# Normalized pointwise network with Strassen-Winograd matmuls and sorted state-space scans

A Trainium2 kernel in Tile, and a series of changes to it. Each change is traced through the code, then its result is given.

The kernel keeps half of a 1024 x 4096 image in SBUF and puts it through normalized pointwise layers; `run` walks over pairs of 512-column blocks, and `multiply` forms seven Strassen-Winograd products per group on TensorE. `b_sets` builds the operand sets in `bsets`, five steps during the previous pair's last units (for the first pair, up front) and four as `late`, while `put` and `add` move PSUM banks into SBUF. With `fine=True` each product is two half units, so a group is 14 half units and a pair 28. The `WX` phase adds a convolution pipeline (`ready`, `due`, `due2`, `due3`) drained by `follow`, and the `WR` phase interleaves its half units with a gathered and scattered chunk scan. Tile sets the semaphores and gives out the slots, while `tc.manual_schedule` leaves the named engines in written order.

## The inputs

The reference program's inputs, by name, type and shape:

~~~text
x: float32 [1, 1024, 64, 64]
L0_conv_log_A: float32 [64]
L0_conv_dt_w: float32 [1, 64]
L0_conv_dt_b: float32 [1]
L0_conv_ln_w: float32 [64, 64]
L0_conv_ln_b: float32 [64, 64]
L1_conv_weight: float32 [1024, 1024]
L1_conv_bias: float32 [1024, 1]
L2_conv_in_proj_w: float32 [3072, 1024]
L2_conv_in_proj_b: float32 [3072]
L2_conv_dw_w: float32 [1024, 1, 3]
L2_conv_dw_b: float32 [1024]
L2_conv_dbc_w: float32 [34, 1024]
L2_conv_dbc_b: float32 [34]
L2_conv_A_log: float32 [2, 8]
L2_conv_Dparam: float32 [2]
L2_conv_mobius: float32 [2, 4]
L2_conv_out_proj_w: float32 [1024, 1024]
L2_conv_out_proj_b: float32 [1024]
L3_conv_weight: float32 [1024, 1024]
L3_conv_bias: float32 [1024, 1]
~~~

## The kernel

This version passes the check below. Parts that the changes do not touch are left out, as marked.

~~~python
from contextlib import ExitStack
import numpy as np
import concourse.bass as bass
import concourse.tile as tile
from concourse import mybir
from concourse._compat import with_exitstack
F32 = mybir.dt.float32
BF16 = mybir.dt.bfloat16
I32 = mybir.dt.int32
AF = mybir.ActivationFunctionType
ALU = mybir.AluOpType
AX = mybir.AxisListType
PSUM = bass.MemoryType.PSUM
DRAM = bass.MemoryType.DRAM
P = 128
C = 1024
HW = 64
N = HW * HW
CT = C // P
NB = 8
FB = N // NB
TPB = FB // P
NT = N // P
R = FB // HW
HEADS, S, DH = 2, 8, 512
NF = 1 + 2 * S
OI = 3 * C // P
FAR = 1e30
LC = P // HEADS
LT = LC - S
NK = -(-N // LT)
NF2 = 3 * HEADS * S
HS = HEADS * S
BW = 64 + NF2
MW = 66
NSPEC = HEADS * S + 1
W1, WX, WR, WG, WO, W3 = range(6)
NW = 3
KH = CT // 2
OG = 2
NG = KH // OG
NP = NB // 2
QB = FB // 2
QO = OG * P
SIDES = {"P1": (0, "b11"), "P2": (1, "b21"), "P6": (4, "t2"), "P7": (5, "t3"), "P5": (3, "t1"),
         "P4": (2, "t4"), "P3": (6, "b22")}
ORDER_A = ["P1", "P2", "P6", "P7", "P5", "P4", "P3"]
ORDER_B = ["P1", "P3", "P2", "P6", "P7", "P5", "P4"]
HN = N // 2
T0 = HN // P
TR = HW // 2
TW = HW // T0
CH = 2
NPIECE = T0 // 4
_PAR = [("b1", CT), ("bin", OI), ("dww", 3 * CT), ("dwb", CT), ("bout", CT), ("b3", CT),
        ("logA", 2), ("lnw", NT), ("lnb", NT), ("dtw", T0), ("dtb", 1),
        ("Alog", S), ("D", 1), ("mob", 4 * HEADS), ("dbcb", HEADS * NF)]
_CST = [("ident", P), ("fold", LC), ("same", P), ("upto", LC), ("far", LC), ("eye", LC), ("eye8", S),
# ... lines 59 to 66 left out
PAR, NPAR = _columns(_PAR)
CST, NCST = _columns(_CST)
@with_exitstack
def tile_net(ctx: ExitStack, tc: tile.TileContext, x, par_d, cst_d, w_d, w2_d, dbcw_d, out):
    nc = tc.nc
    const = ctx.enter_context(tc.tile_pool(name="const", bufs=1))
    psum = ctx.enter_context(tc.tile_pool(name="psum", bufs=2, space=PSUM))
    gemm = [None]
    def ps_tp(name):
        return psum.tile([P, FB], F32, tag="tp", name=name)
    dram = ctx.enter_context(tc.tile_pool(name="dram", bufs=1, space=DRAM))
    def ps_tile(tag, bufs, name):
        pool = psum if tag == "tp" else phase[0]
        return pool.tile([P, FB], F32, tag=tag, bufs=bufs, name=name)
    x0_d, x1_d, x2_d = (dram.tile([C, N], F32, name=f"x{i}_d") for i in range(3))
    s_d = [[[dram.tile([P, KH * OG * P], F32, name=f"s{m}_{g}_{i}_d") for i in range(4)]
            for g in range(NG)] for m in range(NW)]
    s2_d = {m: dram.tile([7, 7, P, 2 * QO], F32, name=f"s2_{m}_d") for m in (WG, WO, W3)}
    res_d = dram.tile([C, N], F32, name="res_d")
    tok_d = dram.tile([HEADS * N + NSPEC, DH + NF2], F32, name="tok_d")
    y_d = dram.tile([HEADS * N + P * NK, DH], F32, name="y_d")
    perm_d = dram.tile([HEADS * N, 1], I32, name="perm_d")
    cst = const.tile([P, NCST], F32, name="cst")
    nc.sync.dma_start(cst, cst_d)
    par = const.tile([P, NPAR], F32, name="par")
    nc.sync.dma_start(par, par_d)
    ident = cst[:, CST["ident"]]
    def pcol(name, i, rows=P):
        at = PAR[name].start + i
        return par[:rows, at : at + 1]
    X = [None] * NB
    places = [2, 3, 0, 1]
    def load(nb, d):
        at = places.pop(0)
        places.append(at)
        X[nb] = image[:, :, at * FB : (at + 1) * FB]
        nc.sync.dma_start(X[nb], d[:, nb * FB : (nb + 1) * FB].rearrange("(ct p) n -> p ct n", p=P))
    def save(nb, d):
        nc.scalar.dma_start(d[:, nb * FB : (nb + 1) * FB].rearrange("(ct p) n -> p ct n", p=P), X[nb])
    small = ctx.enter_context(tc.tile_pool(name="small", bufs=2))
    images = ExitStack()
    xpool = images.enter_context(tc.tile_pool(name="xres", bufs=1))
    image = xpool.tile([P, CT, HN], F32, name="image")
    E_ = mybir.EngineType
    stats = const.tile([P, CT, NB, 6], F32, name="stats")
    def take_stats(nb, ct):
        return nc.vector.bn_stats(stats[:, ct, nb, :], X[nb][:, ct, :])
    eps5 = const.tile([P, 1], F32, name="eps5")
    nc.vector.memset(eps5, 1e-5)
    exp_ln = nc.scalar.preload_act_table_set("natural_log_exp_and_others")
    def finish_of(steps):
        while True:
            try:
                next(steps)
            except StopIteration as stop:
                return stop.value
    def rsqrt(v, n, name, rows=P):
        r = small.tile([P, CT], F32, tag="rs_r", name=f"{name}_r")[:rows, :n]
        t = small.tile([P, CT], F32, tag="rs_t", name=f"{name}_t")[:rows, :n]
# ... lines 126 to 132 left out
    def moments(name, ct0=0, n=CT):
        mv = small.tile([P, 2, CT], F32, tag="gn_mv", name=f"{name}_mv")
        for ct in range(n):
            nc.vector.bn_aggr(mv[:, :, ct], stats[:, ct0 + ct].rearrange("p a b -> p (a b)"))
        return mv[:, 0, :n], mv[:, 1, :n]
    def group_norm(name):
        return finish_of(norm_steps(name, *moments(name)))
    def norm_steps(name, mean, var, n=CT, layernorm=False):
        def tile_(what):
            return small.tile([P, CT], F32, tag=f"gn_{what}", name=f"{name}_{what}")[:, :n]
# ... lines 143 to 163 left out
    src = const.tile([P, NK], I32, name="src")
    dst_ = const.tile([P, NK], I32, name="dst")
    nc.vector.tensor_copy(src, cst[:, CST["from"]].to_broadcast([P, NK]))
    nc.vector.tensor_copy(dst_, cst[:, CST["to"]])
    diag = const.tile([P, LC], F32, name="diag")
    nc.vector.tensor_scalar(diag, cst[:, CST["eye"]], pcol("D", 0), None, ALU.mult)
    with tc.tile_pool(name="spec", bufs=1) as sp:
        rows = sp.tile([NSPEC, DH + NF2], F32, name="spec")
# ... lines 172 to 174 left out
    lines = [const.tile([HEADS * NT, 2, P], F32, name=f"lines{i}") for i in range(2)]
    turned_ = [const.tile([P, 2, HEADS * NT], F32, name=f"turned{i}") for i in range(2)]
    swap = [const.tile([P, 2, P // 2], F32, name=f"swap{i}") for i in range(2)]
    order_i = const.tile([HEADS * NT, P], I32, name="order_i")
    nc.gpsimd.iota(order_i, pattern=[[1, P]], base=0, channel_multiplier=P)
    def make_scores():
        gx, gy = cst[:, CST["gx"]], cst[:, CST["gy"]]
        m4 = par[:, PAR["mob"]].rearrange("p (h i) -> p h i", h=HEADS)
        det = small.tile([P, 2, HEADS], F32, tag="mb_det", name="mb_det")
        for i in range(2):
            nc.vector.tensor_tensor(det[:, i], m4[:, :, i], m4[:, :, 3 - i], ALU.mult)
        dd = small.tile([P, HEADS], F32, tag="mb_d", name="mb_d")
# ... lines 187 to 190 left out
        ms = small.tile([P, HEADS, 4], F32, tag="mb_ms", name="mb_ms")
        nc.vector.tensor_tensor(ms, m4, rs.unsqueeze(2).to_broadcast([P, HEADS, 4]), ALU.mult)
        def t(name):
            return small.tile([P, HEADS, NT], F32, tag=f"mb_{name}", name=f"mb_{name}", bufs=1)
        def tt(out, a, b, op):
            nc.vector.tensor_tensor(out, a, b, op)
        def m(i):
            return ms[:, :, i : i + 1].to_broadcast([P, HEADS, NT])
# ... lines 199 to 231 left out
            def two(x):
                v = x.rearrange("p (u s l) -> p u s l", s=2, l=2 ** bit)
                return v[:, :, 0], v[:, :, 1]
# ... lines 235 to 241 left out
            def like(x):
                return x.rearrange("p (u l) -> p u l", l=2 ** bit)
# ... lines 244 to 254 left out
        def negate(v):
            eng.tensor_scalar(v, v, -1.0, None, ALU.mult)
# ... lines 257 to 302 left out
    def sort_on(quiet, n=2):
        for _ in range(n):
            was = coming[0]
            if was is None or (was == "compare" and not quiet):
                return
            coming[0] = next(order, None)
            if "turn" in (was, coming[0]):
                return
    def pause(n, first=None):
        yield first
        for _ in range(n - 1):
            yield
    def sum_weights(m, pool, dma, parts=2, lag=(0, 0)):
        half = KH * OG * P // parts
        for g, at in ((g, slice(i * half, (i + 1) * half)) for g in range(NG) for i in range(parts)):
            def t(name, src=None):
                w = pool.tile([P, half], F32, tag=f"s_{name}", name=f"s{m}_{g}_{name}_{at.start}", bufs=1)
                if src is not None:
                    dma.dma_start(w, src)
                return w
            a = [t(f"a{i}", w_d[m, g, i][:, at]) for i in range(4)]
            yield from pause(1 + lag[0])
            s3 = t("s3")
            nc.gpsimd.tensor_tensor(s3, a[0], a[2], ALU.subtract)
            nc.gpsimd.tensor_tensor(a[2], a[2], a[3], ALU.add)
            nc.gpsimd.tensor_tensor(a[0], a[2], a[0], ALU.subtract)
            nc.gpsimd.tensor_tensor(a[1], a[1], a[0], ALU.subtract)
            yield from pause(1 + lag[1], True)
            for d, w in zip(s_d[m][g], (a[2], a[0], s3, a[1])):
                dma.dma_start(d[:, at], w)
            yield
    def sum_weights2(m, pool, dma, width=P, lag=(0, 0)):
        eng = nc.gpsimd
        def sub(out, a, b):
            eng.tensor_tensor(out, a, b, ALU.subtract)
        for c in range(2 * QO // width):
            at = slice(c * width, (c + 1) * width)
            w = pool.tile([P, 7, 4, width], F32, tag="s2", name=f"s2_{m}_{c}", bufs=1)
            for i, block in ((0, 0), (1, 1), (2, 3), (5, 2)):
                dma.dma_start(w[:, i], w2_d[m - NW, 4 * block : 4 * block + 4, :, at].rearrange("j p e -> p j e"))
            yield from pause(1 + lag[0])
            eng.tensor_tensor(w[:, 3], w[:, 5], w[:, 2], ALU.add)
            sub(w[:, 5], w[:, 0], w[:, 5])
            sub(w[:, 4], w[:, 3], w[:, 0])
            sub(w[:, 6], w[:, 1], w[:, 4])
            yield from pause(1 + lag[1], True)
            for j, block in enumerate((0, 1, 3)):
                dma.dma_start(s2_d[m][3:, j, :, at].rearrange("i p e -> p i e"), w[:, 3:, block])
            a11, a12, a21, a22 = (w[:, :, j] for j in range(4))
            eng.tensor_tensor(a22, a21, a22, ALU.add)
            sub(a21, a11, a21)
            sub(a11, a22, a11)
            sub(a12, a12, a11)
            yield from pause(1 + lag[1], True)
            for j, v in ((3, a22), (4, a11), (5, a21), (6, a12)):
                dma.dma_start(s2_d[m][:, j, :, at].rearrange("i p e -> p i e"), v)
            yield
    mean0 = const.tile([P, CT], F32, name="mean0")
    sum0 = const.tile([P, CT, 2 * NPIECE], F32, name="sum0")
    sq0 = const.tile([P, CT, 2 * NPIECE], F32, name="sq0")
    with tc.issue_after(exp_ln.ins), tc.tile_pool(name="l0x", bufs=2) as lx, \
            tc.tile_pool(name="l0x2", bufs=1) as lx2, \
            tc.tile_pool(name="wsum0", bufs=1, side="right") as wsum0, \
            tc.tile_pool(name="l0", bufs=2) as l0, tc.tile_pool(name="ps0", bufs=2, space=PSUM) as ps0, \
            tc.manual_schedule(engines={E_.DVE, E_.Activation, E_.Pool, E_.PE, E_.SP}):
        NU, NI = CT // CH * 2, CT // CH * 2 * NPIECE
        low = {}
        def half(u):
            c, h = divmod(u, 2)
            return image[:, c * CH : (c + 1) * CH, :] if h else low[c]
        def bring(u):
            c, h = divmod(u, 2)
            if h == 0:
                low[c] = (lx if c in (1, 2) else lx2).tile([P, CH, HN], F32, tag="low", name=f"low{c}")
            nc.sync.dma_start(half(u), x[c * CH * P : (c + 1) * CH * P, h * HN : (h + 1) * HN].rearrange(
                "(ct p) n -> p ct n", p=P))
        def keep(c):
            return nc.sync.dma_start(x0_d[c * CH * P : (c + 1) * CH * P, :HN].rearrange(
                "(ct p) n -> p ct n", p=P), low[c])
        for u in (0, 1, 2, 3, 4, 5, 7):
            bring(u)
        negA0 = const.tile([P, 2], F32, name="negA0")
        nc.scalar.activation(negA0, par[:, PAR["logA"]], AF.Exp)
        nc.vector.tensor_scalar_mul(negA0, negA0, -1.0)
        negA = const.tile([P, S], F32, name="negA")
        nc.scalar.activation(negA, par[:, PAR["Alog"]], AF.Exp)
        nc.vector.tensor_scalar_mul(negA, negA, -1.0)
        dtm = l0.tile([P, T0, P], F32, name="dtm", bufs=1)
        for t in range(T0):
            nc.gpsimd.tensor_scalar(dtm[:, t, :], cst[:, CST["row"]], pcol("dtw", t), None, ALU.mult)
        carry = l0.tile([P, 2, T0], F32, name="carry", bufs=1)
        nc.vector.memset(sum0, 0.0)
        nc.vector.memset(sq0, 0.0)
        nmean0 = l0.tile([P, CT], F32, name="nmean0", bufs=1)
# ... lines 397 to 410 left out
        def normalize(n):
# ... lines 412 to 414 left out
            xn[n] = l0.tile([P, 2, TR, HW // 4], F32, tag=f"xn{k}", name=f"xn{n}")
            part = half(u)[:, k, :].rearrange("p (r a g w) -> p a g r w", r=TR, a=2, g=2)[:, q]
            nc.scalar.activation(xn[n], part, AF.Identity, bias=bias[:, k : k + 1], scale=scale[:, k : k + 1])
        def tile_in(u, t, k):
            v = xn[4 * u + CH * (t // 8) + k].rearrange("p g r w -> p (g r w)")
            return v.rearrange("p (g b j) -> p g j b", g=2, j=4)[:, t // 4 % 2, t % 4]
        def turn_in(i, share):
            u, g = divmod(i, NPIECE)
            XT[i] = l0.tile([P, 4, CH * P], F32, tag="xt", name=f"xt{i}", bufs=10)
# ... lines 424 to 437 left out
        def row_dt(i):
            u, g = divmod(i, NPIECE)
            if g == 0:
                PD[u] = ps0.tile([P, FB], F32, tag="pd", name=f"pd{u}")
# ... lines 442 to 444 left out
        def decay(u, step):
            if step == 0:
                e = l0.tile([P, CH * P], F32, tag="e", name=f"e{u}", bufs=1)
                m = l0.tile([P, CH * P], F32, tag="m", name=f"m{u}", bufs=1)
# ... lines 449 to 457 left out
            else:
                A[u] = ps0.tile([P, FB], F32, tag="a", name=f"a{u}")
# ... lines 460 to 473 left out
        def turn_back(i):
            PB[i] = []
            for k in range(CH):
                pb = ps0.tile([P, 4, P], F32, tag="pb", name=f"pb{i}_{k}")
# ... lines 478 to 489 left out
        def squares(u, j, g=None):
# ... lines 491 to 493 left out
            junk = l0.tile([P, HN // 2], BF16, tag="junk", name=f"junk{u}_{j}_{g}", bufs=1)
# ... lines 495 to 502 left out
        LEAD = 7
# ... lines 504 to 582 left out
        mean1 = const.tile([P, CT], F32, name="mean1")
        var1 = const.tile([P, CT], F32, name="var1")
        off = l0.tile([P, CT], F32, name="off", bufs=1)
# ... lines 586 to 594 left out
    wpool = one_step.enter_context(tc.tile_pool(name="wts", bufs=5, reuse_waits="tile"))
    gemm.append(one_step.enter_context(tc.tile_pool(name="gemm", bufs=2, space=PSUM)))
    bpool = one_step.enter_context(tc.tile_pool(name="bsets", bufs=KH, reuse_waits="tile"))
    turn_ = [0]
    def b_tile(name, k, pair):
        return bpool.tile([P, FB], F32, tag=name, name=f"{name}_{pair}_{k}")
    def b_sets(B, make, first=False, eng=None):
        def plain(name, row, col):
            B[name] = []
            for k in range(KH):
                t = b_tile(name, k, B["name"])
                make(t, row * KH + k, col)
                B[name].append(t)
        def comb(name, one, two, ks, eng):
            if name not in B:
                B[name] = [b_tile(name, k, B["name"]) for k in range(KH)]
            for k in ks:
                eng.tensor_tensor(B[name][k], B[one][k], B[two][k], ALU.subtract)
        slow = nc.vector if first else eng or nc.gpsimd
        plain("b21", 1, 0)
        yield
        plain("b11", 0, 0)
        yield
        plain("b22", 1, 1)
        yield
        plain("t1", 0, 1)
        comb("t1", "t1", "b11", range(KH), nc.vector)
        yield
        comb("t2", "b22", "t1", range(KH), slow)
        yield
        for name, one, two in (("t3", "t2", "b11"), ("t4", "b21", "t2")):
            for ks in ((0, 1), (2, 3)):
                comb(name, one, two, ks, eng or nc.gpsimd)
                yield
    def weights(m, g, i):
        w = wpool.tile([P, KH, OG * P], F32, tag="w", name=f"w{m}_{g}_{i}")
# ... lines 631 to 634 left out
    def multiply(m, B, put, add, fine=False):
        for g in range(NG):
            one, two = ("A", "B") if turn_[0] == 0 else ("B", "A")
            turn_[0] ^= 1
            def banks(tag, what):
                return [gemm[-1].tile([P, FB], F32, tag=tag, name=f"mm{what}_{m}_{B['name']}_{g}_{i}")
                        for i in range(OG)]
            def product(to, i, name, fresh):
                w = weights(m, g, i)
                for o in range(OG):
                    for k in range(KH):
                        nc.tensor.matmul(to[o], w[:, k, o * P : (o + 1) * P], B[name][k],
                                         start=(fresh and k == 0), stop=(k == KH - 1),
                                         skip_group_check=True)
                    if fine and o == 0:
                        yield True
            def out(fn, row, col, ps):
                for o in range(OG):
                    fn(row * KH + g * OG + o, col, ps[o])
            b = banks(two, 2)
            yield from product(b, 1, "b21", True)
            out(put, 0, 0, b)
            yield
            a = banks(one, 1)
            yield from product(a, 0, "b11", True)
            out(add, 0, 0, a)
            yield
            b = banks(two, 3)
            yield from product(b, 6, "b22", True)
            out(put, 0, 1, b)
            yield
            yield from product(a, 4, "t2", False)
            out(put, 1, 0, a)
            yield
            b = banks(two, 7)
            yield from product(b, 5, "t3", True)
            out(put, 1, 1, b)
            yield
            yield from product(a, 3, "t1", False)
            out(add, 0, 1, a)
            out(add, 1, 1, a)
            yield
            yield from product(b, 2, "t4", False)
            out(add, 1, 0, b)
            yield
    def run(pairs, mats, make, put, add, before=None, after=None, last_eng=None, fine=False, tell=False):
        def sets(i):
            B = {"name": f"{mats[0]}_{pairs[i]}"}
            def steps():
                if before is not None:
                    before(pairs[i])
                yield from b_sets(B, lambda t, ct, col: make(t, ct, 2 * pairs[i] + col), first=(i == 0),
                                  eng=last_eng if i == len(pairs) - 1 else None)
            return B, steps()
        B, steps = sets(0)
        for _ in range(5):
            next(steps)
        for i, pair in enumerate(pairs):
            late = steps
            nxt, steps = sets(i + 1) if i + 1 < len(pairs) else (None, iter(()))
            left = 7 * NG * len(mats)
            for m in mats:
                for half in multiply(m, B, lambda o, c, ps: put(m, o, 2 * pair + c, ps),
                                     lambda o, c, ps: add(m, o, 2 * pair + c, ps), fine):
                    if half:
                        yield True
                        continue
                    if tell:
                        yield False
                    left -= 1
                    next(steps if left < 5 else late, None)
                    yield
            if after is not None:
                after(pair)
            B = nxt
    def normed(norm):
        scale, bias = norm
        def make(t, ct, nb, eng=[0]):
            sc, bi = scale[:, ct : ct + 1], bias[:, ct : ct + 1]
            nc.scalar.activation(t, X[nb][:, ct, :], AF.Identity, bias=bi, scale=sc)
        return make
    def pointwise(name, m, bias_name, order, src, dst):
        norm = finish_of(norm_steps(f"gn{name}", mean1, var1))
        def before(pair):
            for nb in (2 * pair, 2 * pair + 1):
                if X[nb] is None:
                    load(nb, src)
        def put(m, o, nb, ps):
            part = X[nb][:, o, :]
            nc.vector.scalar_tensor_tensor(part, ps, pcol(bias_name, o), part, ALU.add, ALU.add)
        def add(m, o, nb, ps):
            part = X[nb][:, o, :]
            nc.vector.tensor_tensor(part, ps, part, ALU.add)
            take_stats(nb, o)
        def after(pair):
            for nb in (2 * pair, 2 * pair + 1):
                save(nb, dst)
        yield from run(order, [m], normed(norm), put, add, before, after)
    sum_pool = tc.tile_pool(name="sums", bufs=1, side="right")
    sum1 = sum_pool.__enter__()
    def forget(pairs):
        for pair in pairs:
            X[2 * pair] = X[2 * pair + 1] = None
    EARLY, LATE = [0, 1], [2, 3]
    forget(EARLY)
    order = sort_work()
    coming[0] = next(order)
    sums = (busy for f in (sum_weights(WR, sum1, nc.scalar, lag=(1, 1)),
                               sum_weights2(WG, sum1, nc.scalar, lag=(1, 1))) for busy in f)
    with tc.manual_schedule(engines={E_.DVE, E_.PE, E_.Pool, E_.Activation}):
        for i, _ in enumerate(pointwise("l1", W1, "b1", [3, 2] + EARLY, x0_d, x1_d)):
            busy = next(sums, None) if i % 14 < 13 else None
            sort_on(not busy and 3 < i % 14 < 13)
        for _ in sums:
            pass
    sum_pool.__exit__(None, None, None)
    norm2 = group_norm("gn2")
    def before2(pair):
        for nb in (2 * pair, 2 * pair + 1):
            if X[nb] is None:
                load(nb, x1_d)
    with tc.tile_pool(name="l2a", bufs=2) as pa, tc.tile_pool(name="l2a2", bufs=1) as pa2, \
            tc.tile_pool(name="ps2a", bufs=1, space=PSUM) as psa:
        NV = P + HEADS * NF
        both = pa.tile([P, CT, NV], F32, name="both", bufs=1)
        row = pa2.tile([P, 2 * TPB + 1, HEADS, NF2], F32, name="row", bufs=1)
        carry = pa.tile([P, CT, 2], F32, name="carry", bufs=1)
        end = pa.tile([P, CT], F32, name="end", bufs=1)
        xs, done, accs = {}, {}, {}
        dbcb = par[:, PAR["dbcb"]]
        def tok_rows(t0, q, n, c0, h):
            return tok_d[h * N + t0 : h * N + t0 + q * P, c0 : c0 + n].rearrange("(q p) c -> p q c", p=P)
        def conv(o, nb):
# ... lines 768 to 770 left out
            cv = psa.tile([P, FB], F32, tag="cv", name=f"cvp{n}", bufs=2)
            if side == 1:
                nc.vector.tensor_copy(carry[:, o, :], xo[:, 2 * FB :])
            at = side * FB
            nc.scalar.activation(cv, xo[:, at : at + FB], AF.Identity, bias=pcol("dwb", o),
                                 scale=pcol("dww", 3 * o))
            for t in (1, 2):
                nc.vector.scalar_tensor_tensor(cv, xo[:, at + t : at + t + FB], pcol("dww", 3 * o + t), cv,
                                               ALU.mult, ALU.add)
            if nb == NB - 1:
                e = end[:, o : o + 1]
                nc.vector.tensor_scalar(e, xo[:, 2 * FB : 2 * FB + 1], pcol("dww", 3 * o), pcol("dwb", o),
                                        ALU.mult, ALU.add)
                nc.vector.scalar_tensor_tensor(e, xo[:, 2 * FB + 1 :], pcol("dww", 3 * o + 1), e,
                                               ALU.mult, ALU.add)
            return o, nb, cv
        def turn(o, nb, cv):
# ... lines 788 to 791 left out
            xt = pa.tile([P, TPB, NV], F32, tag="xt", name=f"l2xt{n}", bufs=3)
            for q0 in (0, 2):
                pt = ps_tp(f"l2pt{n}_{q0}")[:, : 2 * NV]
                for q in range(2):
                    nc.tensor.matmul(pt[:, q * NV : (q + 1) * NV], cv[:, (q0 + q) * P : (q0 + q + 1) * P],
                                     both[:, o, :], start=True, stop=True)
                nc.scalar.copy(xt[:, q0 : q0 + 2, :].rearrange("p q c -> p (q c)"), pt)
            if pair not in accs:
                accs[pair] = pa.tile([P, 2 * TPB + 1, HEADS * NF], F32, tag="acc", name=f"acc{pair}", bufs=2)
# ... lines 801 to 810 left out
        def put2a(m, o, nb, ps):
            pair, side = divmod(nb, 2)
            if side == 0:
                xs[o] = pa.tile([P, 2 + 2 * FB], F32, tag="xs", name=f"xs{o}_{pair}", bufs=4)
# ... lines 815 to 819 left out
        CONVS = 2
# ... lines 821 to 833 left out
        def follow():
            made = [conv(*c) for c in due]
            for c in due3:
                turn(*c)
            due3[:] = due2
            due2[:] = []
            for o, nb, ps in made:
                cv = pa.tile([P, FB], F32, tag="cv", name=f"cv{o}_{nb}", bufs=4)
                nc.scalar.activation(cv, ps, AF.Silu)
                due2.append((o, nb, cv))
            due[:] = ready[:CONVS]
            del ready[:CONVS]
        def finish(pair):
            n = 2 * TPB
            yield
            acc = accs[pair].rearrange("p b (h f) -> p b h f", h=HEADS)
            if pair == NP - 1:
                nc.vector.memset(acc[:, n], 0.0)
                nc.scalar.activation(end, end, AF.Silu)
                pe = ps_tp("end_pt")
                nc.tensor.transpose(pe[:CT, :P], end, ident)
                et = pa.tile([CT, P], F32, name="end_t", bufs=1)
                nc.scalar.copy(et, pe[:CT, :P])
                for h in range(HEADS):
                    nc.sync.dma_start(tok_d[h * N + N - 1 : h * N + N, :DH].rearrange("a (b c) -> (a b) c", c=P),
                                      et[h * KH : (h + 1) * KH, :])
                pz = ps_tp("end_dbc")
                for o in range(CT):
                    nc.tensor.matmul(pz[:1, : HEADS * NF], end[:, o : o + 1], both[:, o, P:], start=(o == 0), stop=(o == CT - 1))
                nc.vector.tensor_tensor(accs[pair][:1, n], pz[:1, : HEADS * NF], dbcb[:1], ALU.add)
                n += 1
            def t(name):
                w = pa.tile([P, 2 * TPB + 1, HEADS], F32, tag=f"sp_{name}", name=f"sp_{name}{pair}", bufs=1)
                return w[:, :n]
            f = acc[:, :n]
            v, m, e, u, d = t("v"), t("m"), t("e"), t("u"), t("d")
            nc.vector.tensor_copy(v, f[:, :, :, 0])
            nc.vector.tensor_scalar(m, v, 0.0, None, ALU.max)
            nc.scalar.activation(e, v, AF.Abs)
            nc.scalar.activation(e, e, AF.Exp, scale=-1.0)
            nc.vector.tensor_scalar(u, e, 1.0, None, ALU.add)
            nc.vector.tensor_scalar(d, u, -1.0, None, ALU.add)
            nc.vector.tensor_tensor(d, e, d, ALU.subtract)
            nc.vector.reciprocal(v, u)
            nc.vector.tensor_tensor(d, d, v, ALU.mult)
            nc.scalar.activation(u, u, AF.Ln)
            nc.vector.tensor_tensor(u, u, d, ALU.add)
            nc.vector.tensor_tensor(u, u, m, ALU.add)
            nc.vector.tensor_copy(row[:, :n, :, HS], u)
            t0 = pair * 2 * FB - 1
            for h in range(HEADS):
                nc.vector.tensor_tensor(row[:, :n, h, h * S : (h + 1) * S], f[:, :, h, 1 : 1 + S],
                                        u[:, :, h].unsqueeze(2).to_broadcast([P, n, S]), ALU.mult)
                c0 = (2 * HEADS + h) * S
                nc.vector.tensor_copy(row[:, :n, h, c0 : c0 + S], f[:, :, h, 1 + S :])
                if pair == 0:
                    nc.sync.dma_start(tok_d[h * N : h * N + P - 1, DH:], row[1:, 0, h, :])
                    nc.sync.dma_start(tok_rows(t0 + P, 2 * TPB - 1, NF2, DH, h), row[:, 1 : 2 * TPB, h, :])
                else:
                    nc.sync.dma_start(tok_rows(t0, 2 * TPB, NF2, DH, h), row[:, : 2 * TPB, h, :])
                if n > 2 * TPB:
                    nc.sync.dma_start(tok_d[h * N + N - 1 : h * N + N, DH:], row[:1, 2 * TPB, h, :])
        forget(LATE)
        with tc.manual_schedule(engines={E_.DVE, E_.PE, E_.Pool, E_.Activation}):
            nc.sync.dma_start(both[:, :, P:], dbcw_d)
            nc.gpsimd.tensor_copy(both[:, :, :P], ident.unsqueeze(1).to_broadcast([P, CT, P]))
            nc.gpsimd.memset(row, 0.0)
            ends, i = iter(()), -1
            for half in run(EARLY + LATE, [WX], normed(norm2), put2a, add2a, before2,
                            last_eng=nc.vector, fine=True, tell=True):
                if half:
                    if due3:
                        turn(*due3.pop(0))
                elif half is False:
                    follow()
                if half is not None:
                    continue
                i += 1
                if i > 14 and i % 14 == 4:
                    ends = finish(i // 14 - 1)
                next(ends, None)
                sort_on(3 < i % 14 < 13 or i > 44)
            while coming[0] is not None:
                sort_on(True)
            while ready or due or due2 or due3:
                follow()
            for _ in finish(NP - 1):
                pass
    with tc.tile_pool(name="l2r", bufs=9) as prg, tc.tile_pool(name="l2g", bufs=5) as pgat, tc.tile_pool(name="l2b", bufs=2) as pb, tc.tile_pool(name="l2h", bufs=1) as ph, \
            tc.tile_pool(name="ps2b", bufs=1, space=PSUM) as psb:
        G2 = [ph.tile([P, P], F32, name=f"G{i}") for i in range(2)]
        B2 = [(ph.tile([MW, P], F32, name=f"bts{i}"), ph.tile([MW, S, LC], F32, name=f"cd{i}"))
              for i in range(2)]
        for g in (*G2, *B2[0], *B2[1]):
            nc.gpsimd.memset(g, 0.0)
        eye8 = cst[: HEADS * S, CST["eye8"]]
        turn = cst[:, CST["ident"].start : CST["fold"].stop]
        part, silus = {}, []
        def put2b(m, o, nb, ps):
            part[o, nb] = prg.tile([P, FB], F32, tag="rg", name=f"rg{o}_{nb}")
            nc.scalar.copy(part[o, nb], ps)
        def add2b(m, o, nb, ps):
            r = part.pop((o, nb))
            nc.vector.tensor_tensor(r, ps, r, ALU.add)
            silus.append((o, nb, r))
        def activate(n):
            for o, nb, r in silus[:n]:
                nc.scalar.activation(r, r, AF.Silu, bias=pcol("bin", CT + o))
            for o, nb, r in silus[:n]:
                nc.sync.dma_start(res_d[o * P : (o + 1) * P, nb * FB : (nb + 1) * FB], r)
            del silus[:n]
        rows, decay_, steps_ = {}, {}, {}
        def gather(k):
            rows[k] = g = pgat.tile([P, DH + NF2], F32, tag="g", name=f"g{k}")
            nc.gpsimd.indirect_dma_start(
                out=g[:, :], out_offset=None, in_=tok_d[:, :],
                in_offset=bass.IndirectOffsetOnAxis(ap=src[:, k : k + 1], axis=0),
            )
        def step_sums(k):
            steps_[k] = ds = pb.tile([P, LC], F32, tag="ds", name=f"ds{k}")
            nc.scalar.activation(ds, cst[:, CST["upto"]], AF.Identity, scale=rows[k][:, DH + HS : DH + HS + 1])
        def turn_rows(k):
            pr = ps_tp(f"pr{k}")
            R, BC, D = pr[:, :LC], pr[:BW, LC : LC + P + LC], pr[:, 2 * LC + P : 3 * LC + P]
            nc.tensor.matmul(BC, rows[k][:, DH + NF2 - BW :], turn, start=True, stop=True)
            nc.tensor.matmul(R, cst[:, CST["same"]], steps_.pop(k), start=True, stop=True)
            return R, BC, D
        def spread_decay(k, R, BC, D):
            bts, cd = B2[k % 2]
            cts = pb.tile([HS, LC], F32, tag="cts", name=f"cts{k}")
# ... lines 964 to 967 left out
            cj = pb.tile([P, 1], F32, tag="cj", name=f"cj{k}")
            nc.vector.scalar_tensor_tensor(D, R, 1.0, cst[:, CST["eye"]], ALU.mult, ALU.mult,
                                           accum_out=cj)
            nc.vector.scalar_tensor_tensor(D, R, cj, cst[:, CST["far"]], ALU.subtract, ALU.max)
            E = decay_[k] = pb.tile([P, S, LC], F32, tag="E", name=f"E{k}")
            nc.vector.tensor_tensor(E, D.unsqueeze(1).to_broadcast([P, S, LC]),
                                    negA.unsqueeze(2).to_broadcast([P, S, LC]), ALU.mult)
        def cross(k):
            bts, cd = B2[k % 2]
            pg = psb.tile([P, FB], F32, tag="g", name=f"pg{k}")
            nc.tensor.matmul(pg, bts, cd.rearrange("p s t -> p (s t)"), start=True, stop=True)
            return pg
        def weigh(k, pg):
            E = decay_.pop(k)
            Ef = E.rearrange("p s t -> p (s t)")
            nc.vector.tensor_tensor(Ef, Ef, pg, ALU.mult)
            K = pg[:, :LC]
# ... lines 985 to 988 left out
        def apply(k):
            py = psb.tile([P, FB], F32, tag="y", name=f"py{k}")
            nc.tensor.matmul(py, G2[k % 2], rows.pop(k)[:, :DH], start=True, stop=True)
            if k + 1 < NK:
                for h in range(HEADS):
                    nc.scalar.copy(rows[k + 1][h * LC : h * LC + S, :DH], py[h * LC : h * LC + S])
            y = pb.tile([P, DH], F32, tag="y", name=f"y{k}")
            nc.scalar.copy(y, py)
            return y
        def scatter(k, y):
            nc.gpsimd.indirect_dma_start(
                out=y_d[:, :], out_offset=bass.IndirectOffsetOnAxis(ap=dst_[:, k : k + 1], axis=0),
                in_=y[:, :], in_offset=None,
            )
        forget(EARLY)
        units = run(LATE + EARLY, [WR], normed(norm2), put2b, add2b, before2, fine=True)
        total, first, given = NP * 2 * NG * 7, 11, 0
        sums = (None for m in (WO, W3) for _ in sum_weights2(m, ph, nc.sync, 64))
        def next_units(upto):
            nonlocal given
            if given < upto:
                given += 1
                next(units, None)
        pgs = {}
        with tc.manual_schedule(engines={E_.DVE, E_.PE, E_.Pool, E_.Activation}):
            while given < first:
                next_units(first)
            for k in range(4):
                gather(k)
            step_sums(0)
            for k in range(-1, NK + 1):
                upto = first + (k + 2) * (total - first) // (NK + 2)
                turned = turn_rows(k + 1) if k + 1 < NK else None
                if k > 0:
                    weigh(k - 1, pgs.pop(k - 1))
                if turned is not None:
                    spread_decay(k + 1, *turned)
                if k + 2 < NK:
                    step_sums(k + 2)
                next_units(upto)
                y = apply(k - 1) if k > 0 else None
                if 0 <= k < NK:
                    pgs[k] = cross(k)
                if k + 1 < NK:
                    nc.scalar.activation(decay_[k + 1], decay_[k + 1], AF.Exp)
                if y is not None:
                    scatter(k - 1, y)
                if 3 < k + 4 < NK:
                    gather(k + 4)
                next_units(upto)
                next(sums, None)
                if len(silus) > 4 or k > NK - 4:
                    activate(4)
            while given < total:
                next_units(total)
            next(units, None)
            while silus:
                activate(4)
            for _ in sums:
                pass
    one_step.close()
    images.close()
    wq = ctx.enter_context(tc.tile_pool(name="wq", bufs=10, reuse_waits="tile"))
    xq = ctx.enter_context(tc.tile_pool(name="xq", bufs=4, reuse_waits="tile"))
    bq = ctx.enter_context(tc.tile_pool(name="bq", bufs=13, reuse_waits="tile"))
    tq = ctx.enter_context(tc.tile_pool(name="tq", bufs=2, reuse_waits="tile"))
    yq = ctx.enter_context(tc.tile_pool(name="yq", bufs=2, reuse_waits="tile"))
    pq = ctx.enter_context(tc.tile_pool(name="pq", bufs=2, space=PSUM))
    JOB, HALVES = 49, {"C": (0, 0), "Q": (1, 1), "V": (1, 0)}
    def two_steps(jobs, norm, src_d):
# ... lines 1059 to 1062 left out
        def then(slot, f):
            at.setdefault(slot, []).append(f)
        def tile_of(j, name):
            if (j, name) not in held:
                held[j, name] = bq.tile([P, KH, FB], F32, tag="b", name=f"q{name}_{jobs[j][1]}_{jobs[j][2]}")
            return held[j, name]
        def piece(t, row, col):
            return t[:, 2 * row : 2 * row + 2, col * QB : (col + 1) * QB]
        def rows_of(d, row, nb, k0=0, n=KH):
            r0 = (row * KH + k0) * P
            return d[r0 : r0 + n * P, nb * FB : (nb + 1) * FB].rearrange("(k p) n -> p k n", p=P)
        def fetch(d, pair, row, col, key):
            held[key] = t = xq.tile([P, KH, FB], F32, tag="x", name="x" + "_".join(map(str, key)))
            nc.scalar.dma_start(t, rows_of(d, row, 2 * pair + col))
        def less(eng, to, a, b):
            eng.tensor_tensor(to, a, b, ALU.subtract)
        def fill(j, name, row, col, k):
            ct = row * KH + k
            nc.scalar.activation(tile_of(j, name)[:, k], held[j, "x", name][:, k], AF.Identity,
                                 bias=norm[1][:, ct : ct + 1], scale=norm[0][:, ct : ct + 1])
        def comb(j, to, a, b, k):
            less(nc.vector, tile_of(j, to)[:, k], tile_of(j, a)[:, k], tile_of(j, b)[:, k])
        def inner_sum(j, name, i):
# ... lines 1086 to 1090 left out
            inner[j, name, t] = tq.tile([P, 2, QB], F32, tag=t, name=f"{t}_{name}_{jobs[j][1]}_{jobs[j][2]}")
# ... lines 1092 to 1107 left out
        def load_y(j, name, row, col):
            held[j, "y", name] = t = yq.tile([P, TPB, DH], F32, tag="y", name=f"yq{jobs[j][2]}_{name}")
# ... lines 1110 to 1112 left out
        def quarter_stats(t, row, nb, k):
            nc.vector.bn_stats(stats[:, row * KH + k, nb, :], t[:, k])
# ... lines 1115 to 1119 left out
            def on(slot, f, *a):
                then(s0 + slot, lambda: f(*a))
# ... lines 1122 to 1137 left out
            def alias(to, old):
                held[j, to] = tile_of(j, old)
# ... lines 1140 to 1145 left out
            def add_in(eng, to, a, row, col):
                x, y = piece(tile_of(j, to), row, col), piece(tile_of(j, a), row, col)
                eng.tensor_tensor(x, x, y, ALU.add)
# ... lines 1149 to 1165 left out
                def hand_over():
                    for new, old in (("b11", "C"), ("b21", "V"), ("b12", "Z"), ("b22", "Q")):
                        held[j + 1, new] = tile_of(j, old)
# ... lines 1169 to 1202 left out
                def take_image(name=name, nb=nb, row=row, k=0):
                    nc.gpsimd.dma_start(tile_of(j, name)[:, k : k + 2], rows_of(x1_d, row, nb, k, 2), accum_op=ALU.add)
                def keep(name=name, nb=nb, row=row):
                    nc.scalar.dma_start(rows_of(x2_d, row, nb), tile_of(j, name))
# ... lines 1207 to 1233 left out
        def product(j, outer, name):
            _, m, pair = jobs[j]
            (a, block), (b, operand) = SIDES[outer], SIDES[name]
            w = wq.tile([P, 2, QO], F32, tag="w", name=f"wq{m}_{pair}_{outer}{name}")
            if a < 3 and b < 3:
                d = w2_d[m - NW, 4 * (0, 1, 3)[a] + (0, 1, 3)[b]]
            else:
                d = s2_d[m][a, b]
            nc.sync.dma_start(w, d.rearrange("p (k o) -> p k o", k=2))
            rhs = inner[j, block, operand]
            new = name in ("P1", "P2", "P3", "P7")
            tag = {"P1": "a", "P6": "a", "P5": "a", "P7": "b7", "P4": "b7"}.get(name, "b23")
            if new:
                bank[j, outer, tag] = pq.tile([P, OG, QB], F32, tag=tag, name=f"q{m}_{pair}_{outer}{name}")
            ps = bank[j, outer, tag]
            for o in range(OG):
                for k in range(2):
                    nc.tensor.matmul(ps[:, o, :], w[:, k, o * P : (o + 1) * P], rhs[:, k, :],
                                     start=(new and o == 0 and k == 0), stop=(k == 1), skip_group_check=True)
            for kind, row, col in {"P1": [("put", 0, 0)], "P2": [("add", 0, 0)], "P6": [("put", 1, 0)],
                                   "P7": [("put", 1, 1)], "P5": [("put", 0, 1), ("add", 1, 1)],
                                   "P4": [("add", 1, 0)], "P3": [("add", 0, 1)]}[name]:
                emit(j, outer, kind, row, col, ps)
# ... lines 1257 to 1282 left out
def _constants():
# ... lines 1284 to 1294 left out
    c[: HEADS * S, CST["eye8"]] = np.tile(np.eye(S), (HEADS, 1))
# ... lines 1296 to 1305 left out
    c[:, CST["gx"]] = np.tile(lin, HW).reshape(NT, P).T
    c[:, CST["gy"]] = np.repeat(lin, HW).reshape(NT, P).T
    return c
_OUT = (1, C, HW, HW)
def kernel(**inputs):
# ... lines 1311 to 1313 left out
    def cols(a):
        return a.reshape(-1, P).T
    def rows(a):
        return np.broadcast_to(a.reshape(1, -1), (P, a.size))
# ... lines 1318 to 1324 left out
    def pixels(a):
        return a.reshape(2, TR, 4, 4, 4).transpose(1, 3, 0, 2, 4).reshape(P, 2 * T0)
# ... lines 1327 to 1329 left out
    par[:, PAR["dtw"]] = np.tile(g["L0_conv_dt_w"].reshape(4, TW, 4).transpose(1, 0, 2).reshape(TW, T0), (TR, 1))
# ... lines 1331 to 1335 left out
    def halves(w):
        v = w.reshape(2, NG, OG * P, 2, KH, P)
        return v.transpose(1, 0, 3, 5, 4, 2).reshape(NG, 4, P, KH * OG * P)
    def quarters(w):
        v = w.reshape(2, 2, QO, 2, 2, 2, P)
        return v.transpose(0, 3, 1, 4, 6, 5, 2).reshape(16, P, 2 * QO)
# ... lines 1342 to 1352 left out
    args = [nc.dram_tensor(k, v.shape, F32, kind="ExternalInput").ap() for k, v in arrays.items()]
    out = nc.dram_tensor("out_0_dram", (C, N), F32, kind="ExternalOutput").ap()
# ... lines 1355 to 1359 left out
~~~

## The check

Each version is built for the chip and then run in the instruction-level simulator with its race detector on. The run must end, and the outputs must be finite and agree with the reference within bounds. A version can fail by a data race (a PSUM bank conflict among them), a semaphore race, a deadlock, NaN or inf, wrong values, a read of memory that it has not written, or a refusal by the build. The simulator fills memory that was never written with NaN and refuses most reads of bytes that still belong to an earlier tile. Tile gives a tile its slot at its first write; tiles of one tag take their slots in the order in which the code first writes them, while other ready work may be reordered; a deadlock over slots is found when the kernel is built.

## Change 1, to the kernel above

~~~diff
--- before.py
+++ after.py
@@ -677,7 +677,8 @@
             yield from product(b, 2, "t4", False)
             out(add, 1, 0, b)
             yield
-    def run(pairs, mats, make, put, add, before=None, after=None, last_eng=None, fine=False, tell=False):
+    last_B = [None]
+    def run(pairs, mats, make, put, add, before=None, after=None, last_eng=None, fine=False, tell=False, B=None):
         def sets(i):
             B = {"name": f"{mats[0]}_{pairs[i]}"}
             def steps():
@@ -686,9 +687,12 @@
                 yield from b_sets(B, lambda t, ct, col: make(t, ct, 2 * pairs[i] + col), first=(i == 0),
                                   eng=last_eng if i == len(pairs) - 1 else None)
             return B, steps()
-        B, steps = sets(0)
-        for _ in range(5):
-            next(steps)
+        if B is None:
+            B, steps = sets(0)
+            for _ in range(5):
+                next(steps)
+        else:
+            steps = iter(())
         for i, pair in enumerate(pairs):
             late = steps
             nxt, steps = sets(i + 1) if i + 1 < len(pairs) else (None, iter(()))
@@ -706,7 +710,7 @@
                     yield
             if after is not None:
                 after(pair)
-            B = nxt
+            last_B[0], B = B, nxt
     def normed(norm):
         scale, bias = norm
         def make(t, ct, nb, eng=[0]):
@@ -753,6 +757,23 @@
         for nb in (2 * pair, 2 * pair + 1):
             if X[nb] is None:
                 load(nb, x1_d)
+    rg_pool = tc.tile_pool(name="l2r", bufs=4)
+    rg_pools = [rg_pool.__enter__()]
+    part, silus = {}, []
+    def put2b(m, o, nb, ps):
+        rg_pools.append(rg_pools.pop(0))
+        part[o, nb] = rg_pools[-1].tile([P, FB], F32, tag="rg", name=f"rg{o}_{nb}")
+        nc.scalar.copy(part[o, nb], ps)
+    def add2b(m, o, nb, ps):
+        r = part.pop((o, nb))
+        nc.vector.tensor_tensor(r, ps, r, ALU.add)
+        silus.append((o, nb, r))
+    def activate(n):
+        for o, nb, r in silus[:n]:
+            nc.scalar.activation(r, r, AF.Silu, bias=pcol("bin", CT + o))
+        for o, nb, r in silus[:n]:
+            nc.sync.dma_start(res_d[o * P : (o + 1) * P, nb * FB : (nb + 1) * FB], r)
+        del silus[:n]
     with tc.tile_pool(name="l2a", bufs=2) as pa, tc.tile_pool(name="l2a2", bufs=1) as pa2, \
             tc.tile_pool(name="ps2a", bufs=1, space=PSUM) as psa:
         NV = P + HEADS * NF
@@ -915,12 +936,24 @@
                 sort_on(3 < i % 14 < 13 or i > 44)
             while coming[0] is not None:
                 sort_on(True)
+            forget(EARLY)
+            units = run([3, 2] + EARLY, [WR], normed(norm2), put2b, add2b, before2, fine=True, B=last_B[0])
+            total, first, given = NP * 2 * NG * 7, 13, 0
+            def next_units(upto):
+                nonlocal given
+                if given < upto:
+                    given += 1
+                    next(units, None)
             while ready or due or due2 or due3:
                 follow()
+                for _ in range(2):
+                    next_units(total)
+                activate(len(silus))
             for _ in finish(NP - 1):
                 pass
-    with tc.tile_pool(name="l2r", bufs=9) as prg, tc.tile_pool(name="l2g", bufs=5) as pgat, tc.tile_pool(name="l2b", bufs=2) as pb, tc.tile_pool(name="l2h", bufs=1) as ph, \
+    with tc.tile_pool(name="l2r2", bufs=5) as prg, tc.tile_pool(name="l2g", bufs=5) as pgat, tc.tile_pool(name="l2b", bufs=2) as pb, tc.tile_pool(name="l2h", bufs=1) as ph, \
             tc.tile_pool(name="ps2b", bufs=1, space=PSUM) as psb:
+        rg_pools.append(prg)
         G2 = [ph.tile([P, P], F32, name=f"G{i}") for i in range(2)]
         B2 = [(ph.tile([MW, P], F32, name=f"bts{i}"), ph.tile([MW, S, LC], F32, name=f"cd{i}"))
               for i in range(2)]
@@ -928,20 +961,6 @@
             nc.gpsimd.memset(g, 0.0)
         eye8 = cst[: HEADS * S, CST["eye8"]]
         turn = cst[:, CST["ident"].start : CST["fold"].stop]
-        part, silus = {}, []
-        def put2b(m, o, nb, ps):
-            part[o, nb] = prg.tile([P, FB], F32, tag="rg", name=f"rg{o}_{nb}")
-            nc.scalar.copy(part[o, nb], ps)
-        def add2b(m, o, nb, ps):
-            r = part.pop((o, nb))
-            nc.vector.tensor_tensor(r, ps, r, ALU.add)
-            silus.append((o, nb, r))
-        def activate(n):
-            for o, nb, r in silus[:n]:
-                nc.scalar.activation(r, r, AF.Silu, bias=pcol("bin", CT + o))
-            for o, nb, r in silus[:n]:
-                nc.sync.dma_start(res_d[o * P : (o + 1) * P, nb * FB : (nb + 1) * FB], r)
-            del silus[:n]
         rows, decay_, steps_ = {}, {}, {}
         def gather(k):
             rows[k] = g = pgat.tile([P, DH + NF2], F32, tag="g", name=f"g{k}")
@@ -1000,19 +1019,11 @@
                 out=y_d[:, :], out_offset=bass.IndirectOffsetOnAxis(ap=dst_[:, k : k + 1], axis=0),
                 in_=y[:, :], in_offset=None,
             )
-        forget(EARLY)
-        units = run(LATE + EARLY, [WR], normed(norm2), put2b, add2b, before2, fine=True)
-        total, first, given = NP * 2 * NG * 7, 11, 0
         sums = (None for m in (WO, W3) for _ in sum_weights2(m, ph, nc.sync, 64))
-        def next_units(upto):
-            nonlocal given
-            if given < upto:
-                given += 1
-                next(units, None)
         pgs = {}
         with tc.manual_schedule(engines={E_.DVE, E_.PE, E_.Pool, E_.Activation}):
             while given < first:
-                next_units(first)
+                next_units(total)
             for k in range(4):
                 gather(k)
             step_sums(0)
@@ -1046,6 +1057,7 @@
                 activate(4)
             for _ in sums:
                 pass
+    rg_pool.__exit__(None, None, None)
     one_step.close()
     images.close()
     wq = ctx.enter_context(tc.tile_pool(name="wq", bufs=10, reuse_waits="tile"))
~~~

The change starts the `WR` product in the tail of the `WX` phase, reusing that phase's last operand sets through `last_B`, and splits the `rg` tiles between alternating pools `l2r` and `l2r2`. Two things are to be checked: whether each `rg` tile that `put2b` writes finds a slot whose release does not depend on later work, and whether `last_B[0]` holds complete, still-live sets for pair 3.

Until `rg_pools.append(prg)`, `rg_pools` lists only `l2r`, `bufs=4`. The last `WX` unit, `out(add, 1, 0, b)`, completes block 6 of rows 6 and 7, which `conv` reads for blocks 6 and 7; with `CONVS = 2` those four take at least four drain passes, so at least eight half units. The first eight put rows 0 and 1 of block 6, which `activate` frees, then rows 0 and 1 of block 7 and rows 4 and 5 of block 6: four slots of four.

The `t3` unit next puts row 4 of block 7, also into `l2r`, which is alone or first in the rotation. Its `nc.scalar.copy` waits for a slot. Rows 4 and 5 of block 6 are freed after the `t4` product, which accumulates into the bank this copy must read first. Rows 0 and 1 of block 7 are freed after an `AF.Silu` written behind this copy on ScalarE. The circle is closed.

`last_B[0]` holds pair 3's seven sets, finished by its fourth unit and retaken only after the tenth `WR` unit, so the operands are sound.

Verdict: it deadlocks.

Result: the version deadlocked.

~~~text
DeadlockException: Deadlock detected!
Tile rg4_7_6647 (needed by I-6648, InstTensorCopy from kernel.py::766) is waiting for a slot of tag 'rg' of pool 'l2r' (bufs=4); all of that tag's slots are held by rg0_7_6518, rg1_7_6520, rg4_6_6554, rg5_6_6556.
Tile s2_4_1_6899 (needed by I-6900, InstDMACopy from kernel.py::342) is waiting for a slot of tag 's2' of pool 'l2h' (bufs=1); all of that tag's slots are held by s2_4_0_6710.
Tile w2_1_5_7041 (needed by I-7042, InstDMACopy from kernel.py::633) is waiting for a slot of tag 'w' of pool 'wts' (bufs=5); all of that tag's slots are held by w2_0_2_6665, w2_1_0_6825, w2_1_1_6739, w2_1_4_6976, w2_1_6_6877.
If the tiles on a line above must be live at the same time, raise bufs= for their tag or give some of them another tag.
  line 1367, in kernel: with tile.TileContext(nc) as tc:
~~~

## Change 2, to the kernel above

This one passes the check and is taken as given; a later change starts from it.

~~~diff
--- before.py
+++ after.py
@@ -677,7 +677,8 @@
             yield from product(b, 2, "t4", False)
             out(add, 1, 0, b)
             yield
-    def run(pairs, mats, make, put, add, before=None, after=None, last_eng=None, fine=False, tell=False):
+    last_B = [None]
+    def run(pairs, mats, make, put, add, before=None, after=None, last_eng=None, fine=False, tell=False, B=None):
         def sets(i):
             B = {"name": f"{mats[0]}_{pairs[i]}"}
             def steps():
@@ -686,9 +687,12 @@
                 yield from b_sets(B, lambda t, ct, col: make(t, ct, 2 * pairs[i] + col), first=(i == 0),
                                   eng=last_eng if i == len(pairs) - 1 else None)
             return B, steps()
-        B, steps = sets(0)
-        for _ in range(5):
-            next(steps)
+        if B is None:
+            B, steps = sets(0)
+            for _ in range(5):
+                next(steps)
+        else:
+            steps = iter(())
         for i, pair in enumerate(pairs):
             late = steps
             nxt, steps = sets(i + 1) if i + 1 < len(pairs) else (None, iter(()))
~~~

## Change 3, on top of change 2

~~~diff
--- before.py
+++ after.py
@@ -345,15 +345,19 @@
             sub(w[:, 5], w[:, 0], w[:, 5])
             sub(w[:, 4], w[:, 3], w[:, 0])
             sub(w[:, 6], w[:, 1], w[:, 4])
-            yield from pause(1 + lag[1], True)
+            if lag[1] is not None:
+                yield from pause(1 + lag[1], True)
             for j, block in enumerate((0, 1, 3)):
                 dma.dma_start(s2_d[m][3:, j, :, at].rearrange("i p e -> p i e"), w[:, 3:, block])
+            if lag[1] is None:
+                yield True
             a11, a12, a21, a22 = (w[:, :, j] for j in range(4))
             eng.tensor_tensor(a22, a21, a22, ALU.add)
             sub(a21, a11, a21)
             sub(a11, a22, a11)
             sub(a12, a12, a11)
-            yield from pause(1 + lag[1], True)
+            if lag[1] is not None:
+                yield from pause(1 + lag[1], True)
             for j, v in ((3, a22), (4, a11), (5, a21), (6, a12)):
                 dma.dma_start(s2_d[m][:, j, :, at].rearrange("i p e -> p i e"), v)
             yield
@@ -757,6 +761,22 @@
         for nb in (2 * pair, 2 * pair + 1):
             if X[nb] is None:
                 load(nb, x1_d)
+    rg_pool = tc.tile_pool(name="l2r", bufs=2)
+    rg_pools = [rg_pool.__enter__()]
+    part, silus = {}, []
+    def put2b(m, o, nb, ps):
+        part[o, nb] = rg_pools[-1].tile([P, FB], F32, tag="rg", name=f"rg{o}_{nb}")
+        nc.scalar.copy(part[o, nb], ps)
+    def add2b(m, o, nb, ps):
+        r = part.pop((o, nb))
+        nc.vector.tensor_tensor(r, ps, r, ALU.add)
+        silus.append((o, nb, r))
+    def activate(n):
+        for o, nb, r in silus[:n]:
+            nc.scalar.activation(r, r, AF.Silu, bias=pcol("bin", CT + o))
+        for o, nb, r in silus[:n]:
+            nc.sync.dma_start(res_d[o * P : (o + 1) * P, nb * FB : (nb + 1) * FB], r)
+        del silus[:n]
     with tc.tile_pool(name="l2a", bufs=2) as pa, tc.tile_pool(name="l2a2", bufs=1) as pa2, \
             tc.tile_pool(name="ps2a", bufs=1, space=PSUM) as psa:
         NV = P + HEADS * NF
@@ -1040,8 +1060,9 @@
                 if 3 < k + 4 < NK:
                     gather(k + 4)
                 next_units(upto)
-                next(sums, None)
-                if len(silus) > 4 or k > NK - 4:
+                if given // 2 % 14 not in (11, 12):
+                    next(sums, None)
+                if len(silus) > 3:
                     activate(4)
             while given < total:
                 next_units(total)
@@ -1050,6 +1071,7 @@
                 activate(4)
             for _ in sums:
                 pass
+    rg_pool.__exit__(None, None, None)
     one_step.close()
     images.close()
     wq = ctx.enter_context(tc.tile_pool(name="wq", bufs=10, reuse_waits="tile"))
~~~

The change adds a `None` lag mode to `sum_weights2`, opens an outer pool `l2r` with earlier copies of `put2b`, `add2b` and `activate`, and alters when `sums` and `activate` advance. Two things are to be checked: whether the `put2b` that `run` receives draws on a pool with enough `rg` slots under the new `activate` condition, and whether all of `s2_d` is written before `product` reads it.

`put2b` and `activate` are local names of `tile_net`; the inner definitions rebind them before `units = run(LATE + EARLY, [WR], ...)`. `run` thus receives the `put2b` that draws on `prg`, `bufs=9`, and the outer pool never gets a tile. Per group, half units 2, 6, 8 and 10 put two tiles each, and 4, 12 and 14 add two, four and two. An iteration issues at most two half units. After 12, `silus` holds six and `activate(4)` leaves two; after 14 it holds four and empties. At most eight tiles lack a written `AF.Silu`, also in the first 11 half units, so nine slots cover them.

Both calls of `sum_weights2` use `lag=(1, 1)` or the default `(0, 0)`, so every `pause` stays. The test on `given // 2 % 14` only delays `next(sums, None)`; `for _ in sums:` finishes the rest before the block closes. Together the stores cover `3:` for `j` 0 to 2 and all rows for `j` 3 to 6. `product` takes the other nine blocks from `w2_d`, and Tile orders its later loads behind those stores.

Verdict: it passes the check.

Result: the version passed the check.

## Change 4, on top of change 3

~~~diff
--- before.py
+++ after.py
@@ -345,19 +345,15 @@
             sub(w[:, 5], w[:, 0], w[:, 5])
             sub(w[:, 4], w[:, 3], w[:, 0])
             sub(w[:, 6], w[:, 1], w[:, 4])
-            if lag[1] is not None:
-                yield from pause(1 + lag[1], True)
+            yield from pause(1 + lag[1], True)
             for j, block in enumerate((0, 1, 3)):
                 dma.dma_start(s2_d[m][3:, j, :, at].rearrange("i p e -> p i e"), w[:, 3:, block])
-            if lag[1] is None:
-                yield True
             a11, a12, a21, a22 = (w[:, :, j] for j in range(4))
             eng.tensor_tensor(a22, a21, a22, ALU.add)
             sub(a21, a11, a21)
             sub(a11, a22, a11)
             sub(a12, a12, a11)
-            if lag[1] is not None:
-                yield from pause(1 + lag[1], True)
+            yield from pause(1 + lag[1], True)
             for j, v in ((3, a22), (4, a11), (5, a21), (6, a12)):
                 dma.dma_start(s2_d[m][:, j, :, at].rearrange("i p e -> p i e"), v)
             yield
@@ -714,7 +710,7 @@
                     yield
             if after is not None:
                 after(pair)
-            B = nxt
+            last_B[0], B = B, nxt
     def normed(norm):
         scale, bias = norm
         def make(t, ct, nb, eng=[0]):
@@ -761,11 +757,13 @@
         for nb in (2 * pair, 2 * pair + 1):
             if X[nb] is None:
                 load(nb, x1_d)
-    rg_pool = tc.tile_pool(name="l2r", bufs=2)
-    rg_pools = [rg_pool.__enter__()]
-    part, silus = {}, []
+    rg_pool = tc.tile_pool(name="l2r", bufs=4)
+    rg_pools, spare = [rg_pool.__enter__()], [4]
+    part, home, silus = {}, {}, []
     def put2b(m, o, nb, ps):
-        part[o, nb] = rg_pools[-1].tile([P, FB], F32, tag="rg", name=f"rg{o}_{nb}")
+        i = home[o, nb] = spare.index(max(spare))
+        spare[i] -= 1
+        part[o, nb] = rg_pools[i].tile([P, FB], F32, tag="rg", name=f"rg{o}_{nb}")
         nc.scalar.copy(part[o, nb], ps)
     def add2b(m, o, nb, ps):
         r = part.pop((o, nb))
@@ -775,6 +773,7 @@
         for o, nb, r in silus[:n]:
             nc.scalar.activation(r, r, AF.Silu, bias=pcol("bin", CT + o))
         for o, nb, r in silus[:n]:
+            spare[home[o, nb]] += 1
             nc.sync.dma_start(res_d[o * P : (o + 1) * P, nb * FB : (nb + 1) * FB], r)
         del silus[:n]
     with tc.tile_pool(name="l2a", bufs=2) as pa, tc.tile_pool(name="l2a2", bufs=1) as pa2, \
@@ -939,12 +938,25 @@
                 sort_on(3 < i % 14 < 13 or i > 44)
             while coming[0] is not None:
                 sort_on(True)
+            forget(EARLY)
+            units = run([3, 2] + EARLY, [WR], normed(norm2), put2b, add2b, before2, fine=True, B=last_B[0])
+            total, first, given = NP * 2 * NG * 7, 13, 0
+            def next_units(upto):
+                nonlocal given
+                if given < upto:
+                    given += 1
+                    next(units, None)
             while ready or due or due2 or due3:
                 follow()
+                for _ in range(2):
+                    next_units(total)
+                activate(len(silus))
             for _ in finish(NP - 1):
                 pass
-    with tc.tile_pool(name="l2r", bufs=9) as prg, tc.tile_pool(name="l2g", bufs=5) as pgat, tc.tile_pool(name="l2b", bufs=2) as pb, tc.tile_pool(name="l2h", bufs=1) as ph, \
+    with tc.tile_pool(name="l2r2", bufs=5) as prg, tc.tile_pool(name="l2g", bufs=5) as pgat, tc.tile_pool(name="l2b", bufs=2) as pb, tc.tile_pool(name="l2h", bufs=1) as ph, \
             tc.tile_pool(name="ps2b", bufs=1, space=PSUM) as psb:
+        rg_pools.append(prg)
+        spare.append(5)
         G2 = [ph.tile([P, P], F32, name=f"G{i}") for i in range(2)]
         B2 = [(ph.tile([MW, P], F32, name=f"bts{i}"), ph.tile([MW, S, LC], F32, name=f"cd{i}"))
               for i in range(2)]
@@ -952,20 +964,6 @@
             nc.gpsimd.memset(g, 0.0)
         eye8 = cst[: HEADS * S, CST["eye8"]]
         turn = cst[:, CST["ident"].start : CST["fold"].stop]
-        part, silus = {}, []
-        def put2b(m, o, nb, ps):
-            part[o, nb] = prg.tile([P, FB], F32, tag="rg", name=f"rg{o}_{nb}")
-            nc.scalar.copy(part[o, nb], ps)
-        def add2b(m, o, nb, ps):
-            r = part.pop((o, nb))
-            nc.vector.tensor_tensor(r, ps, r, ALU.add)
-            silus.append((o, nb, r))
-        def activate(n):
-            for o, nb, r in silus[:n]:
-                nc.scalar.activation(r, r, AF.Silu, bias=pcol("bin", CT + o))
-            for o, nb, r in silus[:n]:
-                nc.sync.dma_start(res_d[o * P : (o + 1) * P, nb * FB : (nb + 1) * FB], r)
-            del silus[:n]
         rows, decay_, steps_ = {}, {}, {}
         def gather(k):
             rows[k] = g = pgat.tile([P, DH + NF2], F32, tag="g", name=f"g{k}")
@@ -1024,19 +1022,11 @@
                 out=y_d[:, :], out_offset=bass.IndirectOffsetOnAxis(ap=dst_[:, k : k + 1], axis=0),
                 in_=y[:, :], in_offset=None,
             )
-        forget(EARLY)
-        units = run(LATE + EARLY, [WR], normed(norm2), put2b, add2b, before2, fine=True)
-        total, first, given = NP * 2 * NG * 7, 11, 0
         sums = (None for m in (WO, W3) for _ in sum_weights2(m, ph, nc.sync, 64))
-        def next_units(upto):
-            nonlocal given
-            if given < upto:
-                given += 1
-                next(units, None)
         pgs = {}
         with tc.manual_schedule(engines={E_.DVE, E_.PE, E_.Pool, E_.Activation}):
             while given < first:
-                next_units(first)
+                next_units(total)
             for k in range(4):
                 gather(k)
             step_sums(0)
~~~

The change starts the `WR` product during the `follow` drain using `last_B[0]`, picks the `rg` pool for each tile by counts in `spare` and `home`, and removes the `None` lag mode. Two things are to be checked: whether the units issued in the drain need no more than `l2r`'s four slots at once, and whether `spare` matches the slots that issued work will free.

The last `WX` unit, `out(add, 1, 0, b)`, completes block 6 of rows 6 and 7, so four convs, for blocks 6 and 7, follow it. Rows 2 and 3 add none: a group writes four `xs` tiles with `bufs=4`, so the next group's first puts retake the slots of its first two rows, whose convs must be written before them. With `CONVS = 2` the loop's last `follow()` takes two, the first drain pass the other two, and `due3` empties in the fourth: eight half units. Of these 2, 6 and 8 put two tiles each, and the second pass activates the first two. Four slots suffice.

`put2b` lowers `spare` at a put; `activate` raises it where the tile's last users, `AF.Silu` and the store, are written. A counted slot is therefore free or freed by earlier-written work. After the drain the counts are 0 and 5, so half unit 10 draws on `l2r2`. With `len(silus) > 3`, at most six tiles of nine slots lack a written `AF.Silu`, so the larger count is positive at every later put.

Verdict: it passes the check.

Result: the version passed the check.
